# A two-layer graph attention network with normalisation, masks and residuals

A Trainium2 kernel in Tile, and a series of changes to it. Each change is traced through the code, then its result is given.

The kernel takes two graphs at a time (`G = 2`), each with 128 nodes and 512 features, and works through `NP` such pairs. Layer 0 normalises and rectifies `x` on the vector and scalar engines, transposes it so that features lie on partitions, and multiplies it by `wk` and by two columns formed from `wv0` and `aw` with a seven-product Strassen scheme on the tensor engine, with partial results in the eight PSUM banks `a1` to `e2`. Setup loads the weights, transposes `wqk`, and forms the layer-1 score matrix in `set1`. Layer 1 then reloads intermediate results from DRAM and treats two pairs at a time. The scheduler derives waits from reads and writes of tiles, while `behind`, `ordered` and `tc.issue_after` add issue order on one engine.

## The inputs

The reference program's inputs, by name, type and shape:

~~~text
x: float32 [128, 128, 512]
adj: float32 [128, 128, 128]
nodemask: float32 [128, 128]
L0_gnn_Wv: float32 [512, 512]
L0_gnn_bv: float32 [512]
L0_gnn_aw: float32 [1024, 1]
L0_gnn_ab: float32 [1]
L0_gnn_Wk: float32 [3, 512, 512]
L0_gnn_bk: float32 [3, 512]
L1_gnn_Wqk: float32 [512, 1024]
L1_gnn_Wv: float32 [512, 512]
~~~

## The kernel

This version passes the check below. Parts that the changes do not touch are left out, as marked.

~~~python
from contextlib import ExitStack
from functools import partial
import concourse.bass as bass
import concourse.tile as tile
from concourse import mybir
from concourse.masks import make_identity
from concourse._compat import with_exitstack
FP = mybir.dt.float32
AF = mybir.ActivationFunctionType
OP = mybir.AluOpType
AX = mybir.AxisListType
@with_exitstack
def kernel_body(
    ctx: ExitStack,
    tc: tile.TileContext,
    x: bass.AP,
    adj: bass.AP,
    nodemask: bass.AP,
    wv0: bass.AP,
    bv0: bass.AP,
    aw: bass.AP,
    ab: bass.AP,
# ... lines 23 to 27 left out
):
    nc = tc.nc
    B, N, D = x.shape
    K = wk.shape[0]
    P = 128
    DC = D // P
    HC = DC // 2
    HD = D // 2
    G = 2
    S32 = 32
    Q = P // S32
    NP = B // G
    EPS = 1e-5
    W2 = HD + 1
    WP = W2 + 3
    assert N == P and B <= P and B % G == 0 and D == 4 * P and K == 3
    NQ = NP // 2
    assert NP % 2 == 0
    const = ctx.enter_context(tc.tile_pool(name="const", bufs=1))
    small = ctx.enter_context(tc.tile_pool(name="small", bufs=3))
    psum = ctx.enter_context(tc.tile_pool(name="psum", bufs=1, space=bass.MemoryType.PSUM))
    dram = ctx.enter_context(tc.tile_pool(name="dram", bufs=3, space=bass.MemoryType.DRAM))
    kept = ctx.enter_context(tc.tile_pool(name="kept", bufs=1))
    layer0 = ExitStack()
    wpool = layer0.enter_context(tc.tile_pool(name="weights0", bufs=1))
    loads = layer0.enter_context(tc.tile_pool(name="loads", bufs=4))
    lefts = layer0.enter_context(tc.tile_pool(name="lefts", bufs=3))
    front = layer0.enter_context(tc.tile_pool(name="front", bufs=2))
    prep_ctx = ExitStack()
    prep = prep_ctx.enter_context(tc.tile_pool(name="prep", bufs=1, side="right"))
    setup_ctx = ExitStack()
    setup = setup_ctx.enter_context(tc.tile_pool(name="setup", bufs=1, side="right"))
    done = {}
    a1, b1, c1, e1, a2, b2, c2, e2 = (psum.tile([P, D], FP, name=n) for n in
                                      ("a1", "b1", "c1", "e1", "a2", "b2", "c2", "e2"))
    set1, set2 = (a1, b1, c1, e1), (a2, b2, c2, e2)
    def behind(what, op, *args, **how):
        with tc.issue_after(done[what]):
            return op(*args, **how)
    def ordered(op, *args, **how):
        with tc.issue_after(done["mm"]):
            done["mm"] = op(*args, **how).ins
    def bcast(ap, offset, n):
        return bass.AP(tensor=ap.tensor, offset=ap.offset + offset, ap=[[0, P], [1, n]])
    xg, ag, agb = {}, {}, {}
    def load_x(p, queue=nc.sync):
        xg[p] = loads.tile([P, G, D], FP, name="xg")
        queue.dma_start(xg[p], x[p * G:(p + 1) * G].rearrange("b n d -> n b d"))
    def load_adj(p):
        s = slice(p * G, (p + 1) * G)
        ag[p] = loads.tile([P, G, N], FP, name="ag", bufs=3)
        nc.sync.dma_start(ag[p], adj[s].rearrange("b n m -> n b m"))
        agb[p] = loads.tile([P, G, Q, S32], FP, name="agb", bufs=2)
        v = adj[s].rearrange("g (q b) (c i) -> c b (g q) i", b=S32, i=S32)
        for c in range(Q):
            nc.gpsimd.dma_start(agb[p][c * S32:(c + 1) * S32].rearrange("p g q i -> p (g q) i"), v[c])
    nc.scalar.preload_act_table_set("natural_log_exp_and_others")
    n2 = DC * 2 * W2
    w2 = kept.tile([P, n2 + 4 * HC * WP], FP, name="w2")
    r2 = w2[:, :n2].rearrange("p (c o) -> p c o", c=DC)
    t2 = w2[:, n2:].rearrange("p (t c o) -> p t c o", t=4, c=HC)[:, :, :, :W2]
    r10 = wpool.tile([P, DC, 2, D], FP, name="r10")
    t10 = wpool.tile([P, 4, HC, D], FP, name="t10")
    rl = prep.tile([P, DC, 2, D], FP, name="rl")
    tl = prep.tile([P, 4, HC, D], FP, name="tl")
    wqk_sb = tl.rearrange("p t c o -> p (t c o)").rearrange("p (c o) -> p c o", c=DC)
    wv0_sb = t10[:, :2].rearrange("p t c o -> p (t c) o")
    wqt = setup.tile([P, DC, Q, DC, S32], FP, name="wqt")
    wkt = setup.tile([P, DC, D], FP, name="wkt")
    aw_bc = setup.tile([P, 2, D], FP, name="aw_bc")
    awj = setup.tile([P, S32], FP, name="awj")
    bkj = setup.tile([P, 2, S32], FP, name="bkj")
    awt = setup.tile([P, S32], FP, name="awt")
    bkt = setup.tile([P, 2, S32], FP, name="bkt")
    nm = setup.tile([B, N], FP, name="nm")
    ab_bc = setup.tile([P, 1], FP, name="ab_bc")
    awc = setup.tile([P, 2, DC], FP, name="awc")
    bvc = setup.tile([P, DC], FP, name="bvc")
    load_x(0)
    for c in range(DC):
        nc.sync.dma_start(wqk_sb[:, c], wqk[c * P:(c + 1) * P])
    load_x(1)
    def blocks32(ap, offset, times, n):
        return bass.AP(tensor=ap.tensor, offset=ap.offset + offset, ap=[[0, times], [S32, n], [1, S32]])
    nc.scalar.dma_start(awj, blocks32(aw, 0, Q, S32))
    nc.gpsimd.dma_start(nm, nodemask)
    nc.gpsimd.dma_start(bkj[:, 0], blocks32(bk, 0, Q, S32))
    nc.gpsimd.dma_start(bkj[:, 1], blocks32(bk, 2 * D, 2 * Q, D // S32))
    ident = const.tile([P, P], FP, name="ident")
    make_identity(nc, ident)
    eps = const.tile([P, 1], FP, name="eps")
    nc.vector.memset(eps, EPS)
    ones = const.tile([P, P], FP, name="ones")
    nc.vector.memset(ones, 1.0)
    bias_a = wpool.tile([P, 2, HD], FP, name="bias_a")
    bias_e = wpool.tile([P, 2, HD], FP, name="bias_e")
    nc.gpsimd.memset(bias_a[:, 0], 0.0)
    nc.gpsimd.memset(bias_e[:, 0], 0.0)
    wcols = [const.tile([P, S32], FP, name=f"wcol{i}") for i in range(3)]
    for t in wcols:
        nc.gpsimd.memset(t, 0.0)
    def rows(dst, w, chunks=range(DC), queue=nc.sync):
        for c in chunks:
            queue.dma_start(dst[c * S32:(c + 1) * S32],
                              w[c * P:(c + 1) * P].rearrange("(f a) o -> a f o", a=S32))
    gate = setup.tile([P, 1], FP, name="gate")
    done["gate"] = nc.gpsimd.tensor_copy(gate, wqk_sb[:, 2, :1]).ins
    weights0 = [(wv0_sb, wv0), (r2[:, :, 1:1 + D], wk[2])] + [(r10[:, :, k], wk[1 - k]) for k in range(2)]
    for dst, w in weights0:
        nc.sync.dma_start(dst, w.rearrange("(f p) o -> p f o", p=P))
    with tc.issue_after(done["gate"]):
        nc.gpsimd.dma_start(bvc, bv0.rearrange("(p c) -> p c", c=DC))
        nc.gpsimd.dma_start(awc, aw.rearrange("(a p c) o -> p a (c o)", a=2, c=DC))
        done["gate"] = nc.gpsimd.dma_start(ab_bc, bcast(ab, 0, 1)).ins
        done["gate"] = nc.gpsimd.tensor_copy(gate, r2[:, DC - 1, D:1 + D]).ins
    load_x(2)
    def spread(dst, col):
        done["spread"] = nc.tensor.transpose(dst, col.to_broadcast([P, P]), ident).ins
    def combine_steps(r, t):
        def step(i, a, b):
            done["right"] = nc.vector.tensor_sub(t[i], a, b).ins
        return [partial(step, 0, r[0, 1], r[0, 0]), partial(step, 1, r[1, 1], t[0]),
                partial(step, 2, r[1, 1], r[0, 1]), partial(step, 3, r[1, 0], t[1])]
    def combined(r, t):
        return dict(zip((5, 6, 7, 4, 1, 2, 3), t + [r[0, 0], r[1, 0], r[1, 1]]))
    def combine(r, t):
        for step in combine_steps(r, t):
            step()
        return combined(r, t)
    def halves(r, n):
        return {(kh, nh): r[:, kh * HC:(kh + 1) * HC, ..., nh * n:(nh + 1) * n]
                for kh in range(2) for nh in range(2)}
    def pairs(t):
        return [t[:, i].rearrange("p c (k o) -> p c k o", k=2) for i in range(4)]
    cz = const.tile([P, 1], FP, name="cz")
    maskT = const.tile([P, B], FP, name="maskT")
    wscale = const.tile([P, B], FP, name="wscale")
    def warm_whole(bank):
        with tc.issue_after(done["mm"]):
            done["mm"] = nc.tensor.matmul(bank.rearrange("p (k n) -> p k n", n=P), ones,
                                          ones[:, None, :].to_broadcast([P, D // P, P]), start=True, stop=True).ins
    def warm(times, bank, start=True):
        for _ in range(times):
            with tc.issue_after(done["mm"]) if "mm" in done else ExitStack():
                done["mm"] = nc.tensor.matmul(bank[:, :P], ones, ones, start=start, stop=True,
                                              skip_group_check=True).ins
    def over_partitions(dst, col, n):
        return nc.vector.transpose(dst.rearrange("p (j r) -> p j r", r=S32), col[:, :, None].to_broadcast([P, n, S32]))
    def attention_vector_columns():
        done["wk"] = behind("wk", nc.vector.transpose, awt, awj).ins
    def attention_vector(a):
        n = D // S32
        done["wk"] = behind("wk", over_partitions, aw_bc[:, a], awt[:, a * n:(a + 1) * n], n).ins
    def attention_columns():
        ucol = setup.tile([P, 2, DC], FP, name="ucol")
        for f in range(DC):
            for a in range(2):
                junk = front.tile([P, D], FP, name="junk", bufs=1)
                done["u"] = nc.vector.scalar_tensor_tensor(
                    junk, wv0_sb[:, f], 1.0, aw_bc[:, a, :], op0=OP.mult, op1=OP.mult, accum_out=ucol[:, a, f:f + 1]).ins
        for a in range(2):
            at = a * (W2 + HD)
            done["u"] = behind("u", nc.vector.tensor_copy, r2[:, :, at:at + 1], ucol[:, a, :, None]).ins
    ccol = small.tile([P, 2], FP, name="ccol", bufs=1)
    def constant_columns():
        for a in range(2):
            behind("right", nc.vector.scalar_tensor_tensor, awc[:, a], awc[:, a], 1.0, bvc, op0=OP.mult,
                   op1=OP.mult, accum_out=ccol[:, a:a + 1])
        done["right"] = behind("right", nc.vector.tensor_copy, c1[:, D - 1:], ab_bc).ins
    def attention_constant():
        for a in range(2):
            ordered(nc.tensor.matmul, c1[:, D - 1:], ones, ccol[:, a:a + 1], start=False, stop=(a == 1),
                    skip_group_check=True)
        nc.vector.tensor_copy(cz, c1[:, D - 1:])
    def masks():
        ordered(nc.tensor.transpose, c1[:, :B], nm, ident[:B, :B])
        nc.scalar.copy(maskT, c1[:, :B])
        nc.scalar.activation(wscale, maskT, AF.Copy, scale=float(D) ** -0.5)
    def bias_columns():
        n = HD // S32
        v = bkt[:, 0, :2 * n]
        behind("wk", nc.vector.transpose, bkt.rearrange("p s j -> p (s j)"), bkj.rearrange("p s r -> p (s r)"))
        nc.vector.tensor_add(v, v, bkt[:, 0, 2 * n:])
        nc.vector.tensor_add(v, v, bkt[:, 1, :2 * n])
        done["wk"] = nc.vector.tensor_sub(v[:, n:], v[:, n:], v[:, :n]).ins
    def bias():
        n = HD // S32
        for i, to in enumerate((bias_a, bias_e)):
            behind("wk", over_partitions, to[:, 1], bkt[:, 0, i * n:(i + 1) * n], n)
    def weights_transposed(chunks):
        banks = [a2, e2, a1, b1, c1, e1]
        for c in chunks:
            for a in range(2):
                bank = banks[(c * 2 + a) % len(banks)]
                pt = bank.rearrange("p (o i) -> p o i", o=DC)
                for o in range(DC):
                    at = a * D + o * P
                    ordered(nc.tensor.transpose, pt[:, o, :], wqk_sb[:, c, at:at + P], ident)
                if a:
                    done["wk"] = behind("wq" if c == HC else "wk", nc.scalar.copy if c == HC else nc.vector.tensor_copy, wkt[:, :, c * P:(c + 1) * P], pt).ins
                else:
                    done["wq"] = behind("wq", nc.scalar.copy, wqt[:, :, :, c, :], pt.rearrange("p o (f a) -> p o f a", f=Q)).ins
    def score_matrix(f):
        bank = set1[f]
        for o in range(DC):
            ordered(nc.tensor.matmul, bank, wqt[:, o, f].rearrange("p c a -> p (c a)"), wkt[:, o],
                    start=(o == 0), stop=(o == DC - 1))
        done["m"] = done["mm"]
        nc.scalar.copy(rl[:, f, 0], bank)
    def statistics(src, gate="warm", middle=None, last="aT"):
        mv = small.tile([P, G, 2], FP, name="mv")
        for j in range(G):
            st = small.tile([P, 6], FP, name="st")
            nc.vector.bn_stats(st, src[:, j, :])
            done["aggr"] = nc.vector.bn_aggr(mv[:, j, :], st).ins
        mean, var = mv[:, :, 0], mv[:, :, 1]
        r = small.tile([P, 6, G], FP, name="r")
        behind(gate, nc.scalar.activation, r[:, 0], var, AF.Ln, bias=eps)
        done["ln"] = nc.scalar.activation(r[:, 1], r[:, 0], AF.Exp, scale=-0.5).ins
        if middle:
            middle()
        behind(last if middle else "warm", nc.vector.tensor_mul, r[:, 2], r[:, 1], r[:, 1])
        nc.vector.scalar_tensor_tensor(r[:, 3], var, EPS, r[:, 2], op0=OP.add, op1=OP.mult)
        nc.vector.tensor_scalar(r[:, 4], r[:, 3], -0.5, 1.5, op0=OP.mult, op1=OP.add)
        rs = small.tile([P, 2, G], FP, name="rs")
        nc.vector.tensor_mul(rs[:, 0], r[:, 1], r[:, 4])
        done["rs"] = nc.vector.scalar_tensor_tensor(rs[:, 1], mean, -1.0, rs[:, 0], op0=OP.mult, op1=OP.mult).ins
        return rs
    def norm_relu(src, permuted=False, rs=None):
        rs = statistics(src) if rs is None else rs
        h = front.tile([P, G, D], FP, name="h")
        for j in range(G):
            to, at = h[:, j, :], src[:, j, :]
            if permuted:
                to, at = unpermuted(to), at.rearrange("p (c f a) -> p c f a", c=DC, f=Q)
            done["h"] = nc.scalar.activation(to, at, AF.Relu, bias=rs[:, 1, j:j + 1], scale=rs[:, 0, j:j + 1]).ins
        return h
    def unpermuted(h):
        return h.rearrange("p (f c a) -> p c f a", c=DC, f=Q)
    HV, LEFT, Y2, PZ, T, TT, X1, HV2, FW = ({} for _ in range(9))
    H2D, ATD, X1D = ([dram.tile(shape, FP, name=f"{name}{p}", bufs=1) for p in range(NP)]
                     for name, shape in (("h2d", [G, P, D]), ("atd", [P, G, N]), ("x1d", [G, P, D])))
    FD = [dram.tile([P, 8, G, HC, N], FP, name=f"fd{q}", bufs=1) for q in range(NQ)]
    FACTORS = (1, 5, 2, 6, 3, 7, 4)
    SLOT = {1: 0, 5: 1, 2: 2, 6: 3, 4: 5, 3: 6, 7: 7}
    L21 = 4
    def by_blocks(h, hd=None):
        hd = dram.tile([G, P, D], FP, name="hd") if hd is None else hd
        nc.sync.dma_start(hd.rearrange("g n d -> n g d"), h)
        hv = front.tile([P, G, Q, P], FP, name="hv")
        v = hd.rearrange("g (q b) (c i) -> c b (g q) i", b=S32, i=P)
        for c in range(DC):
            at = hv[c * S32:(c + 1) * S32].rearrange("p g q i -> p (g q) i")
            done["hv"] = nc.sync.dma_start(at, v[c]).ins
        return hv
    def transposed(hv, dst):
        for j in range(G):
            nc.vector.transpose(dst[:, j].rearrange("p f (n b) -> p f n b", n=Q),
                                hv[:, j].rearrange("p n (f a) -> p f n a", f=Q))
    def transposed_by_pe(h, dst, banks):
        for j in range(G):
            pt = banks[j].rearrange("p (f n) -> p f n", f=Q)
            for f in range(Q):
                ordered(nc.tensor.transpose, pt[:, f, :], h[:, j, f * P:(f + 1) * P], ident)
            (nc.vector.tensor_copy if j else nc.scalar.copy)(dst[:, j], pt)
    def left_sums(hT):
        blocks = {(j, kh): hT[:, j, kh * HC:(kh + 1) * HC].rearrange("p c n -> p (c n)")
                  for j in range(G) for kh in range(2)}
        s = lefts.tile([P, 4, HC * N], FP, name="sx")
        nc.vector.tensor_add(s[:, 0], blocks[1, 0], blocks[1, 1])
        nc.vector.tensor_sub(s[:, 1], s[:, 0], blocks[0, 0])
        nc.vector.tensor_sub(s[:, 2], blocks[0, 0], blocks[1, 0])
        done["left"] = nc.vector.tensor_sub(s[:, 3], blocks[0, 1], s[:, 1]).ins
        return dict(zip((5, 6, 7, 3, 1, 2, 4), [s[:, i] for i in range(4)] +
                        [blocks[0, 0], blocks[0, 1], blocks[1, 1]]))
    def strassen(banks, left, right, s, first, ends, steps={}, gate="warm", second="warm", seventh="warm"):
        w = right[1].shape[2:]
        a, b, c, e = (t[:, :w[0]] if len(w) == 1 else t for t in banks)
        def product(bank, i, start=False):
            if len(w) > 1:
                bank = bank.rearrange("p (k o) -> p k o", k=w[0])
            for k in range(HC):
                ordered(nc.tensor.matmul, bank, left[i][:, k * P:(k + 1) * P], right[i][:, k],
                        start=(start and k == 0), stop=(k == HC - 1), skip_group_check=True)
            if i in steps:
                steps[i]()
        product(a, 1, first)
        done["ba"] = behind(second, nc.scalar.copy, b, a).ins
        product(e, 5, first)
        done["s"] = behind(gate, nc.scalar.copy, s[:, 0], e).ins
        product(b, 6)
        done["u2"] = behind("s", nc.scalar.copy, c, b).ins
        product(a, 2)
        ends[0, 0](a)
        product(c, 7)
        done["s7"] = behind(seventh, nc.scalar.copy, s[:, 1], c).ins
        ends[1, 1](e, s[:, 1])
        product(b, 3)
        ends[0, 1](b, s[:, 0])
        product(c, 4)
        ends[1, 0](c)
    def norm0(p, rs=None):
        h = norm_relu(xg[p], True, rs)
        HV[p] = by_blocks(h)
    def begin(p):
        hT = lefts.tile([P, G, DC, N], FP, name="x")
        transposed(HV.pop(p), hT)
        LEFT[p] = left_sums(hT)
    def for_layer1(p):
        q, second = divmod(p, 2)
        if p == 0:
            FW[0] = left.tile([P, 8, G, HC, N], FP, name="fw")
        f = FW[0]
        blocks, hv = f[:, L21:SLOT[4] + 1] if second else f[:, 0:SLOT[2] + 1:2], HV2.pop(p)
        for j in range(G):
            for k in range(2):
                done["c12"] = nc.vector.transpose(blocks[:, k, j].rearrange("p f (n b) -> p f n b", n=Q),
                                                  hv[:, j].rearrange("p n (k f a) -> p k f n a", k=2, f=HC)[:, k]).ins
        if second:
            store_left(q, slice(SLOT[4], SLOT[4] + 1))
# ... lines 348 to 351 left out
    def store_left(q, slots):
        if q >= 0:
            done["fd"] = nc.gpsimd.dma_start(FD[q].rearrange("p o j k n -> p o (j k n)")[:, slots],
                                             FW[0].rearrange("p o j k n -> p o (j k n)")[:, slots]).ins
    def outer_left_sums():
# ... lines 357 to 362 left out
    def y2(p, steps={}, gate=None, after="ln"):
        add = partial(behind, gate, nc.vector.tensor_add) if gate else nc.vector.tensor_add
        y = Y2[p] = front.tile([P, G, 2, WP], FP, name="y2")[:, :, :, :W2]
        s = front.tile([P, 2, WP * 2], FP, name="s", bufs=1)[:, :, :W2]
        def y00(a):
            done["y00"] = behind(after if gate else "warm", nc.scalar.copy, y[:, 0, 0], a).ins
        def y10(c):
            done["y10"] = nc.scalar.copy(y[:, 1, 0], c).ins
        strassen(set2, LEFT[p], right2, s, True, {
            (0, 0): y00,
            (1, 1): lambda e, t: add(y[:, 1, 1], e, t),
            (0, 1): lambda b, t: add(y[:, 0, 1], b, t),
            (1, 0): y10}, steps, seventh="y00")
        if p > 1:
            t = small.tile([P, G, S32], FP, name="pzt", bufs=1)
            behind(gate or "warm", nc.vector.transpose, t, y[:, :, 0, :S32])
            d = dram.tile([G, Q, S32], FP, name="pzd")
            nc.gpsimd.dma_start(d.rearrange("g q b -> q g b"), t[::S32])
            PZ[p] = front.tile([P, G, N], FP, name="pz")
            done["pzq"] = nc.gpsimd.dma_start(PZ[p].rearrange("p g n -> p (g n)"), bcast(d, 0, G * N)).ins
        else:
            PZ[p] = a2[:, :G * N].rearrange("p (g n) -> p g n", g=G)
    def spread_columns(p):
        for j in range(G):
            spread(PZ[p][:, j, :], Y2[p][:, j, 0, :1])
    Z = {}
    def attention(p, early_work=None):
        attention_exp(p, early_work)
        attention_t(p)
        attention_adj(p)
    def attention_exp(p, early_work=None, gate="warm"):
        y, pz = Y2[p], PZ.pop(p)
        z = Z[p] = front.tile([P, G, N], FP, name="z", bufs=1)
# ... lines 396 to 403 left out
    def attention_adj(p):
        aT = front.tile([P, G, N], FP, name="aT", bufs=1)
# ... lines 406 to 410 left out
    def attention_t(p, gate="warm"):
        a, z = ag.pop(p), Z.pop(p)
        d = small.tile([P, 2, G], FP, name="d")
# ... lines 414 to 418 left out
        t = T[p] = front.tile([P, G, N], FP, name="t", bufs=1)
# ... lines 420 to 422 left out
    TV = {}
    def t_by_blocks(p):
        t, td = T.pop(p), dram.tile([G, P, N], FP, name="td")
        done["td"] = nc.sync.dma_start(td.rearrange("g n m -> n g m"), t).ins
        tv = front.tile([P, D], FP, name="junk", bufs=1)[:, :G * N].rearrange("p (g q i) -> p g q i", g=G, q=Q)
# ... lines 428 to 431 left out
    def t_from_blocks(p):
        tt = TT[p] = front.tile([P, G, N], FP, name="tt", bufs=1)
        done["tt"] = behind("e", nc.vector.transpose, tt.rearrange("p g n -> p (g n)"),
                            TV.pop(p).rearrange("p g q i -> p (g q i)")).ins
    MASKED = {}
    def masked(p, gate):
        aT = MASKED.pop(p)
        for j in range(G):
            b = p * G + j
            behind(gate, nc.scalar.activation, aT[:, j, :], aT[:, j, :], AF.Copy, scale=maskT[:, b:b + 1])
        nc.sync.dma_start(ATD[p], aT)
    def t_transposed(p):
        t, tt = T.pop(p), front.tile([P, G, N], FP, name="tt", bufs=1)
# ... lines 445 to 448 left out
        TT[p] = tt
    def seed_a():
        nc.scalar.copy(a1, bias_a.rearrange("p k o -> p (k o)"))
    def seed_e():
        nc.scalar.copy(e1, bias_e.rearrange("p k o -> p (k o)"))
    def bias_last(bank, bias):
        part = bank[:, HD:]
        nc.vector.tensor_add(part, part, bias[:, 1])
    def own_set(p):
        return set2 if p == NP - 1 else set1
    def blocks1(p):
        a, b, c, e = own_set(p)
        return [(0, 0, a), (1, 1, e), (0, 1, b), (1, 0, c)]
    def y10(p, steps):
        s = front.tile([P, 2, WP * 2], FP, name="s", bufs=1)[:, :, :D]
        def end12(b, t):
            done["c12"] = behind("tt" if 1 < p < NP - 1 else "rs" if p else "t", nc.vector.tensor_add, b, b, t).ins
# ... lines 466 to 481 left out
    def inner(p):
        y = Y2.pop(p)
        z = front.tile([P, G, 2, HD], FP, name="zz", bufs=1)
# ... lines 485 to 489 left out
    def outer(p, z):
        tt, xs = TT.pop(p), xg.pop(p)
        hb = X1[p] = front.tile([P, G, D], FP, name="x1")
# ... lines 493 to 510 left out
    RS2 = {}
    def norm2_statistics(p, gate="u2", middle=None):
        RS2[p] = statistics(X1[p], gate, middle)
        done["rs2"] = done["rs"]
    rightl = {}
    RWD = {o: dram.tile([P, 7, HD], FP, name=f"rwd{o}", bufs=1) for o in FACTORS}
    FIRST = 1 + 2 * DC
    LAST = FIRST + 4 * len(FACTORS)
    PIECES = [(o, slice(i, 7 if i == 5 else i + 1)) for o in FACTORS[:4] for i in range(6)]
    OUTER = ({(kh, k): rl[:, kh * HC:(kh + 1) * HC, k] for kh in range(2) for k in range(2)}, [tl[:, i] for i in range(4)])
    STAGED = {}
    def prepare(o, i, stage):
        r = {(k, h): rightl[o][:, k, h * HD:(h + 1) * HD] for k in range(2) for h in range(2)}
        if i == 0:
            STAGED[o] = stage.tile([P, 4, HD], FP, name="stage")
        t = STAGED[o]
        def store():
            behind("pzq", nc.gpsimd.dma_start, RWD[o][:, i], t[:, i])
            if i < 3:
                behind("pzq", nc.gpsimd.dma_start, RWD[o][:, 4 + i], r[((0, 0), (1, 0), (1, 1))[i]])
        return combine_steps(r, [t[:, j] for j in range(4)])[i:i + 1], store
    INNER = {5: 0, 6: 1, 7: 2, 3: 3}
    RIGHT = {5: 0, 6: 1, 7: 2, 4: 3, 1: 4, 2: 5, 3: 6}
    F, IN, H2, AT = {}, {}, {}, {}
    def put(engine, op, *args, **how):
        if engine in done:
            with tc.issue_after(done[engine]):
                done[engine] = op(*args, **how).ins
        else:
            done[engine] = op(*args, **how).ins
    def dve(op, *args, **how):
        put("dve", op, *args, **how)
    def act(op, *args, **how):
        put("act", op, *args, **how)
    def pool(op, *args, **how):
        put("pool", op, *args, **how)
    def sync(*args):
        put("sync", nc.sync.dma_start, *args)
    def swdge(*args, **how):
        put("pool", nc.gpsimd.dma_start, *args, **how)
    def load_left(q, load, halves=(0, 1)):
        if q not in F:
            F[q] = f0 if q % 2 == 0 else back[2].tile([P, 8, G, HC, N], FP, name="f")
        for i in halves:
            half = slice(SLOT[4] if i else 0, 8 if i else L21)
            load(F[q][:, half].rearrange("p o j k n -> p (o j k n)"),
                 FD[q][:, half].rearrange("p o j k n -> p (o j k n)"))
    def inner_sums(q, factors, space=None):
        first, n = min(SLOT[o] for o in factors), len(factors)
        v = F[q][:, first:first + n]
        s = early.tile([P, 4, n, N], FP, name=f"in{first}") if space is None else space.rearrange(
            "p o j k n -> p (o j k n)")[:, :4 * n * N].rearrange("p (i o n) -> p i o n", i=4, o=n)
        b = {(j, k): v[:, :, j, k] for j in range(G) for k in range(2)}
        for o in factors:
            IN[q, o] = s[:, :, SLOT[o] - first]
        return [lambda: dve(nc.vector.tensor_add, s[:, 0], b[1, 0], b[1, 1]),
                lambda: dve(nc.vector.tensor_sub, s[:, 1], s[:, 0], b[0, 0]),
                lambda: dve(nc.vector.tensor_sub, s[:, 2], b[0, 0], b[1, 0]),
                lambda: dve(nc.vector.tensor_sub, s[:, 3], b[0, 1], s[:, 1])]
    warm(7, e2)
    warm_whole(b2)
    done["warm"] = done["mm"]
    h0_rs = statistics(xg[0])
    done["wk"], done["wq"] = done["rs"], done["ln"]
    weights_transposed(range(1))
    h0 = behind("wq", norm_relu, xg[0], rs=h0_rs)
    done["wq"] = done["h"]
    attention_vector_columns()
    attention_vector(0)
    warm_whole(c2)
    weights_transposed(range(1, 2))
    attention_vector(1)
    bias_columns()
    warm(2, b2, False)
    weights_transposed(range(2, 3))
    warm(2, b2, False)
    weights_transposed(range(3, 4))
    hT0 = lefts.tile([P, G, DC, N], FP, name="x")
    transposed_by_pe(h0, hT0, (a1, b1))
    masks()
    bias()
    rs1 = behind("wk", statistics, xg[1], "wq")
    LEFT[0] = left_sums(hT0)
    behind("left", attention_columns)
    for p in range(2):
        behind("gate", load_adj, p)
    for f in range(Q):
        score_matrix(f)
    behind("wq", norm0, 1, rs1)
    with tc.issue_after(done["u"]):
        right2 = combine(halves(r2, W2), [t2[:, i] for i in range(4)])
    constant_columns()
    with tc.issue_after(done["right"]):
        right10 = combine(halves(r10, HD), pairs(t10))
    with tc.issue_after(done["right"]), tc.issue_after(done["m"]):
        y2(0, {7: attention_constant})
        seed_a()
        seed_e()
        spread_columns(0)
        attention(0)
    with tc.issue_after(done["hv"]):
        load_x(3)
        load_adj(2)
    RS0 = {}
    for p in range(NP):
        weights, weights_end = [], None
        if DC < p <= 2 * DC:
            weights = combine_steps(*OUTER)[p - DC - 1:p - DC]
            weights_end = lambda: rightl.update(combined(*OUTER))
        elif FIRST <= p < LAST:
            o, i = divmod(p - FIRST, 4)
            weights, weights_end = prepare(FACTORS[o], i, stage)
        def between():
            if p == 0:
                RS0[2] = behind("t", statistics, xg[2])
                behind("rs", begin, 1)
                return
            if p + 2 < NP:
                behind("t", begin, p + 2)
            if p + 3 < NP:
                RS0[p + 3] = behind("left", statistics, xg[p + 3],
                                    middle=(lambda: [behind("aggr", step) for step in weights]) if weights else None, last="right")
        if p == NP - 1:
            behind("aggr", attention_t, p)
        def norms():
            at = p + 3 if p else 2
            if at < NP:
                behind("s7", norm0, at, RS0.pop(at))
        steps = {1: between, 3: norms}
        if p in T:
# ... lines 641 to 674 left out
        if p == 0:
            setup_ctx.close()
            left = layer0.enter_context(tc.tile_pool(name="left", bufs=1))
            stage_ctx = ExitStack()
            stage = stage_ctx.enter_context(tc.tile_pool(name="stage", bufs=2, side="right"))
        if p + 2 < NP:
            def ahead():
                attention_exp(p + 1, gate="aggr")
                attention_adj(p + 1)
            def statistics_and_ahead():
                norm2_statistics(p, middle=ahead)
                attention_t(p + 1, "rs2")
                t_by_blocks(p + 1)
# ... lines 688 to 696 left out
        if p == LAST:
            stage_ctx.close()
            prep_ctx.close()
            early = ctx.enter_context(tc.tile_pool(name="early", bufs=1, side="right"))
            RW = {o: early.tile([P, 7, HD], FP, name=f"rw{o}") for o in FACTORS[:4]}
    def left1(q, o, i):
        if i in INNER:
            return IN[q, o][:, INNER[i]]
        j, k = {1: (0, 0), 2: (0, 1), 4: (1, 1)}[i]
        return F[q][:, SLOT[o], j, k]
    C, W, PW, S = {}, {}, {}, {}
    layer0.close()
    back = [ctx.enter_context(tc.tile_pool(name=f"back{i}", bufs=1)) for i in range(4)]
    def begin_quad(q):
        S[q] = [back[0].tile([P, 2, D], FP, name=f"s{i}") for i in (1, 2)]
        C[q] = back[3 if q % 3 else 0].tile([P, 4, G, 2, HD], FP, name="c", bufs=2 if q % 3 else 1)
        W[q] = wcols[q % 3]
    def load_rest(q, load):
        H2[q] = back[2 + q % 2].tile([P, 2, G, D], FP, name="h2")
        AT[q] = back[3 * (q % 2)].tile([P, 2, G, N], FP, name="at")
# ... lines 717 to 722 left out
    for o in FACTORS[4:]:
        RW[o] = back[1].tile([P, 7, HD], FP, name=f"rw{o}")
        swdge(RW[o], RWD[o])
    load_left(1, swdge)
    F[NQ - 1] = back[3].tile([P, 8, G, HC, N], FP, name="f31")
    def load_blocks(p):
        at = F[NQ - 1][:, 6:8].rearrange("p o j k n -> p o (j k n)")
        v = H2D[p].rearrange("g (q b) (c i) -> c b (g q) i", b=S32, i=P)
        for c in range(DC):
            sync(at[c * S32:(c + 1) * S32].rearrange("p g (q i) -> p (g q) i", q=Q), v[c])
        return at.rearrange("p g (q i) -> p g q i", q=Q)
# ... lines 734 to 736 left out
        def one(k, j):
            dve(nc.vector.transpose, blocks[:, k, j].rearrange("p f (n b) -> p f n b", n=Q),
                hv[:, j].rearrange("p n (k f a) -> p k f n a", k=2, f=HC)[:, k])
        return [partial(one, k, j) for j in range(G) for k in range(2)]
    def last_left_sums():
        fv = F[NQ - 1].rearrange("p o j k n -> p o (j k n)")
        at = {o: fv[:, i] for o, i in SLOT.items()}
        return [lambda: dve(nc.vector.tensor_add, at[5], fv[:, L21], at[4]),
                lambda: dve(nc.vector.tensor_sub, at[6], at[5], at[1]),
                lambda: dve(nc.vector.tensor_sub, at[7], at[1], fv[:, L21]),
                lambda: dve(nc.vector.tensor_sub, at[3], at[2], at[6])]
    def copy(to, at):
        act(nc.scalar.copy, to, at)
    def one_round(q, banks, factors, s, ends, direct=False, early=None):
        n = len(factors)
        a, b, c, e = (t[:, :n * HD] for t in banks)
        s = s[:, :, :n * HD]
        v = [t.rearrange("p (s d) -> p s d", s=n) for t in (a, b, c, e)]
        sv = s.rearrange("p k (s d) -> p k s d", s=n)
        def product(bank, i, start=False):
            for at, o in enumerate(factors):
                ordered(nc.tensor.matmul, bank[:, at * HD:(at + 1) * HD], left1(q, o, i), RW[o][:, RIGHT[i]],
                        start=start and at == 0, stop=True, skip_group_check=True)
        def p1():
            product(a, 1, True)
            copy(b, a)
        def p5():
            product(e, 5, True)
            if early:
                early(v[3])
            else:
                copy(s[:, 0], e)
        def p6():
            product(b, 6)
            copy(c, b)
        def p2():
            product(a, 2)
            ends[0, 0](v[0])
# ... lines 775 to 783 left out
        def p3():
            product(b, 3)
            if early:
                ends[0, 1](v[1])
            else:
                ends[0, 1](v[1], sv[:, 0])
        def p4():
            product(c, 4)
            ends[1, 0](v[2])
        return [p1, p5, p6, p2, p7, p3, p4]
    def plain_ends(to):
        return {(0, 0): lambda a: copy(to(0, 0), a),
                (1, 1): lambda e, t: dve(nc.vector.tensor_add, to(1, 1), e, t),
                (0, 1): lambda b, t: dve(nc.vector.tensor_add, to(0, 1), b, t),
                (1, 0): lambda c: copy(to(1, 0), c)}
    def adding_ends(to, other, last=False):
        def one(i, j):
            return lambda a: dve(nc.vector.tensor_add, to(i, j), a, other(i, j))
# ... lines 802 to 810 left out
    def together(first, second, work={}):
        for i, steps in enumerate(zip(first, second)):
            for step in steps:
                step()
            if i in work:
                work[i]()
    def peaks(w, pw, at=0):
        w = w[:, :6 * 2 * G].rearrange("p (k g) -> p k g", g=2 * G)
        n = pw.shape[1]
        peak = small.tile([P, n], FP, name=f"peak{n}")
# ... lines 821 to 824 left out
    def exp(v, pw, peak, j):
        ej = back[3].tile([P, N], FP, name="ej", bufs=2)
        act(nc.scalar.activation, ej, pw[:, j, :], AF.Exp, bias=peak[:, j:j + 1], accum_out=v[:, 2, j:j + 1])
    def exp_own(v, pw, peak):
        act(nc.scalar.activation, v[:, 4], v[:, 3], AF.Exp)
    def factors(v, pw, peak):
        dve(nc.vector.reciprocal, v[:, 5], v[:, 2])
        dve(nc.vector.tensor_mul, v[:, 3], v[:, 4], v[:, 5])
    def scale(q, pair, j):
        v = C[q][:, pair, j].rearrange("p h d -> p (h d)")
        at = 3 * 2 * G + pair * G + j
        act(nc.scalar.activation, v, v, AF.Copy, scale=W[q][:, at:at + 1])
    def spread_scores(col):
        t = small.tile([P, S32], FP, name="pwt", bufs=1)
        dve(nc.vector.transpose, t, col)
        d = dram.tile([S32, Q, S32], FP, name="pwd")
        sync(d.rearrange("g q b -> q g b"), t)
        dst = back[3].tile([P, 2 * G, N], FP, name="pw")
        sync(dst.rearrange("p g n -> p (g n)"), bcast(d, 0, 2 * G * N))
        return dst
    def scores(q, pair, y):
        for j in range(G):
            junk = back[0].tile([P, D], FP, name="junk")
# ... lines 848 to 851 left out
    def values(q, pair):
        return C[q][:, pair].rearrange("p j h d -> p j (h d)")
    def add_x1(q, pair):
        swdge(values(q, pair), X1D[2 * q + pair].rearrange("g n d -> n g d"), accum_op=OP.add)
    def store(q, pair):
        p = 2 * q + pair
        sync(out[p * G:(p + 1) * G].rearrange("b n d -> n b d"), values(q, pair))
    AGG = {}
    def aggregate(q):
        AGG[q] = back[0].tile([P, 2, G, D], FP, name="agg")
        for i, bank in enumerate((a1, a2, e1, e2)):
            pair, j = divmod(i, 2)
            ordered(nc.tensor.matmul, bank, AT[q][:, pair, j], H2[q][:, pair, j], start=True, stop=True)
            copy(AGG[q][:, pair, j], bank)
    def outer(q, i):
        return C[q][:, i].rearrange("p j h d -> p (j h d)")
# ... lines 868 to 876 left out
    def last_block(q):
        behind = IN[q + 1, LATE[0]][:, 3, :1] if q + 2 < NQ else W[q][:, 2 * G - 1:2 * G]
        pool(nc.gpsimd.tensor_copy, gate, behind)
        pool(nc.gpsimd.tensor_add, outer(q, 1), outer(q, 3), outer(q, 1))
    def work(*steps):
        def all():
            for step in steps:
                step()
        return all
    def nothing():
        pass
    EARLY, LATE = FACTORS[:4], FACTORS[4:]
    gate = small.tile([P, 1], FP, name="gate", bufs=1)
    sums = inner_sums(0, LATE)
    for q in range(NQ - 1):
# ... lines 892 to 940 left out
        if q == NQ - 2:
            del hooks[5], hooks[6]
            sums = inner_sums(NQ - 1, LATE, back[2].tile([P, 8, G, HC, N], FP, name="f"))
# ... lines 944 to 957 left out
    x1 = back[2].tile([P, 2, G, D], FP, name="h2")
# ... lines 959 to 963 left out
    def c_(k, i, j):
        return c[:, k, i, j]
    def in_place(to):
        return lambda bank: dve(nc.vector.tensor_add, to, bank, to)
    def first_copied(i, j):
        def end(bank):
            copy(c_(0, i, j), bank[:, 0])
            dve(nc.vector.tensor_add, c_(2, i, j), bank[:, 1], c_(0, i, j))
        return end
    def first_added(i, j):
        def end(bank, t):
            dve(nc.vector.tensor_add, c[:, 0:3:2, i, j], bank, t)
            dve(nc.vector.tensor_add, c_(2, i, j), c_(2, i, j), c_(0, i, j))
        return end
    def second_chained(i, j):
        def end(bank):
            dve(nc.vector.tensor_add, c_(1, i, j), bank[:, 0], c_(0, i, j))
            dve(nc.vector.tensor_add, c_(3, i, j), bank[:, 1], c_(1, i, j))
        return end
    def second_added(i, j):
        def end(bank, t):
            in_place(c[:, 1::2, i, j])(bank)
            in_place(c_(3, i, j))(bank[:, 0])
        return end
    def second_p5():
        t = s2[:, 0].rearrange("p (k d) -> p k d", k=2)
        pool(nc.gpsimd.tensor_add, c[:, 1, :, 1], c[:, 0, :, 1], t[:, 0:1].to_broadcast([P, G, HD]))
        pool(nc.gpsimd.tensor_add, c[:, 3, :, 1], c[:, 1, :, 1], t[:, 1:2].to_broadcast([P, G, HD]))
# ... lines 992 to 995 left out
    def a_h2(g):
        pair, j = divmod(g, 2)
        bank = (a2, e2, b2, c2)[g]
        ordered(nc.tensor.matmul, bank, AT[q][:, pair, j], H2[q][:, pair, j], start=True, stop=True)
        if pair:
            copy(AGG[q][:, j], bank)
    def spread_columns_of(w, bank, at, n):
        spread = bank[:, :n * N] if n > G else bank[:, HD:]
        spread = spread.rearrange("p (g n) -> p g n", g=n)
        for j in range(n):
            ordered(nc.tensor.transpose, spread[:, j], w[:, at + j:at + j + 1].to_broadcast([P, P]), ident)
        return peaks(w, spread, at)
    AGG[q] = back[0].tile([P, G, D], FP, name="agg")
    def score(pair, j, y):
        junk = back[0].tile([P, D], FP, name="junk")
        b, at = (2 * q + pair) * G + j, pair * G + j
        dve(nc.vector.scalar_tensor_tensor, junk, AGG[q][:, j] if pair else (a2, e2)[j], wscale[:, b:b + 1],
            y[:, j].rearrange("p h d -> p (h d)"), op0=OP.mult, op1=OP.mult, accum_out=W[q][:, at:at + 1])
    def steps(*order):
        for round, i in order:
            round[i]()
# ... lines 1017 to 1055 left out
    def on_s7(i, j):
        return lambda bank: dve(nc.vector.tensor_add, c[:, 0:1, i, j], bank, c[:, 3:4, i, j])
    def both(i, j):
        to = c[:, 1::2, i, j]
        return lambda bank, *t: dve(nc.vector.tensor_add, to, bank.to_broadcast([P, 2, HD]), to)
    def p5_of_r5(k):
        pool(nc.gpsimd.tensor_add, c[:, k, :, 1], c[:, k, :, 1], s1[:, 0:1, :HD].to_broadcast([P, G, HD]))
# ... lines 1063 to 1066 left out
    def seeded(i, j):
        return lambda bank, *t: ordered(nc.tensor.matmul, bank[:, 0], ident, c_(1, i, j), start=False, stop=True,
                                        skip_group_check=True)
    r3 = one_round(q, set1, (3,), s1, {(0, 0): seeded(0, 0), (0, 1): seeded(0, 1), (1, 0): seeded(1, 0),
                                       (1, 1): lambda bank: in_place(c_(1, 1, 1))(bank[:, 0])},
                   early=lambda e: in_place(c[:, 1, :, 1])(e.to_broadcast([P, G, HD])))
    def finish(pair, j, queue, *halves):
        r, at = x1[:, pair, j], 3 * 2 * G + pair * G + j
        for half, v in halves or [(slice(0, D), c[:, 2 * pair + 1, j].rearrange("p h d -> p (h d)"))]:
            dve(nc.vector.scalar_tensor_tensor, r[:, half], v, W[q][:, at:at + 1], r[:, half], op0=OP.mult, op1=OP.add)
        queue.dma_start(out[(2 * q + pair) * G + j], r)
# ... lines 1078 to 1107 left out
_INS = ['x', 'adj', 'nodemask', 'L0_gnn_Wv', 'L0_gnn_bv', 'L0_gnn_aw', 'L0_gnn_ab', 'L0_gnn_Wk',
        'L0_gnn_bk', 'L1_gnn_Wqk', 'L1_gnn_Wv']
def kernel(**inputs):
# ... lines 1111 to 1117 left out
    for name in _INS:
        a = _np.ascontiguousarray(inputs[name])
        arrays[f"in_{name}_dram"] = a
        args.append(nc.dram_tensor(f"in_{name}_dram", a.shape, _mybir.dt.from_np(a.dtype), kind="ExternalInput").ap())
    args.append(nc.dram_tensor("out_0_dram", inputs['x'].shape, _mybir.dt.float32, kind="ExternalOutput").ap())
# ... lines 1123 to 1127 left out
~~~

## The check

Each version is built for the chip and then run in the instruction-level simulator with its race detector on. The run must end, and the outputs must be finite and agree with the reference within bounds. A version can fail by a data race (a PSUM bank conflict among them), a semaphore race, a deadlock, NaN or inf, wrong values, a read of memory that it has not written, or a refusal by the build. The simulator fills memory that was never written with NaN and refuses most reads of bytes that still belong to an earlier tile. Tile gives a tile its slot at its first write; tiles of one tag take their slots in the order in which the code first writes them, while other ready work may be reordered; a deadlock over slots is found when the kernel is built.

## Change 1, to the kernel above

~~~diff
--- before.py
+++ after.py
@@ -127,19 +127,22 @@
     for t in wcols:
         nc.gpsimd.memset(t, 0.0)
     def rows(dst, w, chunks=range(DC), queue=nc.sync):
-        for c in chunks:
-            queue.dma_start(dst[c * S32:(c + 1) * S32],
-                              w[c * P:(c + 1) * P].rearrange("(f a) o -> a f o", a=S32))
+        for f in chunks:
+            queue.dma_start(dst[:, f], bass.AP(tensor=w.tensor, offset=w.offset + f * S32 * D,
+                                               ap=[[P * D, DC], [D, S32], [1, D]]))
     gate = setup.tile([P, 1], FP, name="gate")
     done["gate"] = nc.gpsimd.tensor_copy(gate, wqk_sb[:, 2, :1]).ins
     weights0 = [(wv0_sb, wv0), (r2[:, :, 1:1 + D], wk[2])] + [(r10[:, :, k], wk[1 - k]) for k in range(2)]
-    for dst, w in weights0:
-        nc.sync.dma_start(dst, w.rearrange("(f p) o -> p f o", p=P))
     with tc.issue_after(done["gate"]):
+        for dst, w in weights0[:2]:
+            rows(dst, w, range(HC, DC), nc.gpsimd)
         nc.gpsimd.dma_start(bvc, bv0.rearrange("(p c) -> p c", c=DC))
         nc.gpsimd.dma_start(awc, aw.rearrange("(a p c) o -> p a (c o)", a=2, c=DC))
-        done["gate"] = nc.gpsimd.dma_start(ab_bc, bcast(ab, 0, 1)).ins
-        done["gate"] = nc.gpsimd.tensor_copy(gate, r2[:, DC - 1, D:1 + D]).ins
+        nc.gpsimd.dma_start(ab_bc, bcast(ab, 0, 1))
+        for dst, w in weights0[2:]:
+            rows(dst, w, range(HC, DC), nc.gpsimd)
+    for dst, w in weights0:
+        rows(dst, w, range(HC))
     load_x(2)
     def spread(dst, col):
         done["spread"] = nc.tensor.transpose(dst, col.to_broadcast([P, P]), ident).ins
@@ -327,7 +330,7 @@
         product(c, 4)
         ends[1, 0](c)
     def norm0(p, rs=None):
-        h = norm_relu(xg[p], True, rs)
+        h = norm_relu(xg[p], rs=rs)
         HV[p] = by_blocks(h)
     def begin(p):
         hT = lefts.tile([P, G, DC, N], FP, name="x")
@@ -573,7 +576,7 @@
     h0_rs = statistics(xg[0])
     done["wk"], done["wq"] = done["rs"], done["ln"]
     weights_transposed(range(1))
-    h0 = behind("wq", norm_relu, xg[0], rs=h0_rs)
+    h0 = behind("wq", norm_relu, xg[0], True, h0_rs)
     done["wq"] = done["h"]
     attention_vector_columns()
     attention_vector(0)
@@ -593,7 +596,7 @@
     LEFT[0] = left_sums(hT0)
     behind("left", attention_columns)
     for p in range(2):
-        behind("gate", load_adj, p)
+        load_adj(p)
     for f in range(Q):
         score_matrix(f)
     behind("wq", norm0, 1, rs1)
~~~

The change makes `rows` load chunk by chunk, uses it for every `weights0` entry across two queues, moves the permuted `norm_relu` from `norm0` to `h0`, and drops the second gate. Two things are to be checked: whether `hT0` and `begin`'s `hT` both match the feature order of the weights, and whether the two queues fill all chunks before their readers.

`rows` reads with `ap=[[P * D, DC], [D, S32], [1, D]]` from offset `f * S32 * D`, so partition 32c + a of chunk f receives weight row 128c + 32f + a. With `True`, `norm_relu` stores feature 128c + 32f + a in column 128f + 32c + a of `h0`. `transposed_by_pe` moves column 128f + p to partition p of chunk f, so p = 32c + a holds feature 128c + 32f + a. For `norm0`, `by_blocks` and `transposed` move column 128c + 32f + a to partition 32c + a of chunk f, and the unpermuted column number is the feature. Both paths match the weights.

The gpsimd queue takes `range(HC, DC)`, chunks 2 and 3, and the sync queue takes `range(HC)`, chunks 0 and 1, for all four `weights0` entries: 16 transfers that leave no chunk out. `attention_columns` and `combine` are traced later, so each read waits for the writes it overlaps. `load_adj` fills tiles of its own, two calls against three `ag` and two `agb` slots, so it needs no gate.

Verdict: it passes the check.

Result: the version passed the check.

## Change 2, on top of change 1

~~~diff
--- before.py
+++ after.py
@@ -576,7 +576,7 @@
     h0_rs = statistics(xg[0])
     done["wk"], done["wq"] = done["rs"], done["ln"]
     weights_transposed(range(1))
-    h0 = behind("wq", norm_relu, xg[0], True, h0_rs)
+    h0 = behind("wq", norm_relu, xg[0], rs=h0_rs)
     done["wq"] = done["h"]
     attention_vector_columns()
     attention_vector(0)
~~~

The change calls `norm_relu` for `h0` without the permuted write, so `h0` keeps the feature order of `xg[0]`. Two things are to be checked: whether each partition and chunk that `transposed_by_pe` writes into `hT0` holds the feature whose weight row `rows` puts there, and whether `LEFT[0]` follows the same feature order as the later `LEFT[p]` that share `right2`.

Without `permuted`, column k of `h0` is feature k. `transposed_by_pe` transposes `h[:, j, f * P:(f + 1) * P]` into `pt[:, f, :]`, so partition 32c + a of chunk f in `hT0` holds feature 128f + 32c + a. `rows` puts weight row 128c + 32f + a on that partition and chunk. On partition 32 of chunk 0 (c = 1, a = 0, f = 0), feature 32 meets weight row 128. The two numbers agree only where c = f, which is 4 of 16 blocks, or 128 of 512 features.

`begin` builds the later `LEFT[p]` from `norm0`, whose unpermuted column 128c + 32f + a reaches partition 32c + a of chunk f through `by_blocks` and `transposed`. That is the order of `rows`, so those pairs are right, and `LEFT[0]` alone differs. `strassen` contracts `left[i][:, k * P:(k + 1) * P]` with `right[i][:, k]` partition by partition, and `y2(0, ...)` uses the same `right2`. For 384 features of graphs 0 and 1 the wrong weight row is multiplied, and their outputs are wrong.

Verdict: it gives wrong values.

Result: the version gave wrong values.

~~~text
output 0 (128, 128, 512): relative error 2.702e-02 (under 2e-2 is asked for); farthest at (0, 107, 90): -1.4233179092407227 for 0.051944535225629807
~~~

## Change 3, on top of change 1

~~~diff
--- before.py
+++ after.py
@@ -103,10 +103,14 @@
     ab_bc = setup.tile([P, 1], FP, name="ab_bc")
     awc = setup.tile([P, 2, DC], FP, name="awc")
     bvc = setup.tile([P, DC], FP, name="bvc")
+    for oh in range(2):
+        for ch in range(2):
+            part = [bass.AP(tensor=wqk.tensor, offset=wqk.offset + (ch * HC + c) * P * 2 * D + oh * HD,
+                            ap=[[2 * D, P], [D, 2], [1, HD]]) for c in range(HC)]
+            for c in range(HC):
+                nc.sync.dma_start(wqk_sb[:, ch * HC + c].rearrange("p (a o) -> p a o", a=2)[:, :, oh * HD:(oh + 1) * HD],
+                                  part[c])
     load_x(0)
-    for c in range(DC):
-        nc.sync.dma_start(wqk_sb[:, c], wqk[c * P:(c + 1) * P])
-    load_x(1)
     def blocks32(ap, offset, times, n):
         return bass.AP(tensor=ap.tensor, offset=ap.offset + offset, ap=[[0, times], [S32, n], [1, S32]])
     nc.scalar.dma_start(awj, blocks32(aw, 0, Q, S32))
@@ -131,17 +135,19 @@
             queue.dma_start(dst[:, f], bass.AP(tensor=w.tensor, offset=w.offset + f * S32 * D,
                                                ap=[[P * D, DC], [D, S32], [1, D]]))
     gate = setup.tile([P, 1], FP, name="gate")
-    done["gate"] = nc.gpsimd.tensor_copy(gate, wqk_sb[:, 2, :1]).ins
     weights0 = [(wv0_sb, wv0), (r2[:, :, 1:1 + D], wk[2])] + [(r10[:, :, k], wk[1 - k]) for k in range(2)]
+    for dst, w in weights0[:2]:
+        rows(dst, w)
+        if dst is wv0_sb:
+            load_x(1)
+    done["gate"] = nc.gpsimd.tensor_copy(gate, wv0_sb[:, DC - 1, :1]).ins
     with tc.issue_after(done["gate"]):
-        for dst, w in weights0[:2]:
+        for dst, w in weights0[2:]:
             rows(dst, w, range(HC, DC), nc.gpsimd)
         nc.gpsimd.dma_start(bvc, bv0.rearrange("(p c) -> p c", c=DC))
         nc.gpsimd.dma_start(awc, aw.rearrange("(a p c) o -> p a (c o)", a=2, c=DC))
         nc.gpsimd.dma_start(ab_bc, bcast(ab, 0, 1))
-        for dst, w in weights0[2:]:
-            rows(dst, w, range(HC, DC), nc.gpsimd)
-    for dst, w in weights0:
+    for dst, w in weights0[2:]:
         rows(dst, w, range(HC))
     load_x(2)
     def spread(dst, col):
@@ -217,26 +223,31 @@
         n = HD // S32
         for i, to in enumerate((bias_a, bias_e)):
             behind("wk", over_partitions, to[:, 1], bkt[:, 0, i * n:(i + 1) * n], n)
-    def weights_transposed(chunks):
-        banks = [a2, e2, a1, b1, c1, e1]
-        for c in chunks:
-            for a in range(2):
-                bank = banks[(c * 2 + a) % len(banks)]
-                pt = bank.rearrange("p (o i) -> p o i", o=DC)
-                for o in range(DC):
-                    at = a * D + o * P
-                    ordered(nc.tensor.transpose, pt[:, o, :], wqk_sb[:, c, at:at + P], ident)
-                if a:
-                    done["wk"] = behind("wq" if c == HC else "wk", nc.scalar.copy if c == HC else nc.vector.tensor_copy, wkt[:, :, c * P:(c + 1) * P], pt).ins
-                else:
-                    done["wq"] = behind("wq", nc.scalar.copy, wqt[:, :, :, c, :], pt.rearrange("p o (f a) -> p o f a", f=Q)).ins
-    def score_matrix(f):
+    def weights_transposed(ch, oh, banks):
+        for a, bank in enumerate(banks):
+            pt = bank.rearrange("p (k n) -> p k n", n=P)
+            for c in range(HC):
+                for o in range(HC):
+                    at = a * D + (oh * HC + o) * P
+                    ordered(nc.tensor.transpose, pt[:, o * HC + c if a else c * HC + o, :],
+                            wqk_sb[:, ch * HC + c, at:at + P], ident)
+            if a:
+                done["wk"] = behind("wk", nc.vector.tensor_copy,
+                                    wkt[:, oh * HC:(oh + 1) * HC, ch * HD:(ch + 1) * HD],
+                                    bank.rearrange("p (o n) -> p o n", o=HC)).ins
+            else:
+                done["wq"] = behind("wq", nc.scalar.copy,
+                                    wqt[:, oh * HC:(oh + 1) * HC].rearrange("p o f c a -> p (o f) c a")[
+                                        :, :, ch * HC:(ch + 1) * HC],
+                                    bank.rearrange("p (c o a) -> p o c a", c=HC, a=S32)).ins
+    def score_matrix(f, oh):
         bank = set1[f]
-        for o in range(DC):
+        for o in range(oh * HC, (oh + 1) * HC):
             ordered(nc.tensor.matmul, bank, wqt[:, o, f].rearrange("p c a -> p (c a)"), wkt[:, o],
-                    start=(o == 0), stop=(o == DC - 1))
+                    start=(o == 0), stop=(o == DC - 1), skip_group_check=True)
         done["m"] = done["mm"]
-        nc.scalar.copy(rl[:, f, 0], bank)
+        if oh:
+            done["wq"] = behind("wq", nc.scalar.copy, rl[:, f, 0], bank).ins
     def statistics(src, gate="warm", middle=None, last="aT"):
         mv = small.tile([P, G, 2], FP, name="mv")
         for j in range(G):
@@ -570,35 +581,37 @@
                 lambda: dve(nc.vector.tensor_sub, s[:, 1], s[:, 0], b[0, 0]),
                 lambda: dve(nc.vector.tensor_sub, s[:, 2], b[0, 0], b[1, 0]),
                 lambda: dve(nc.vector.tensor_sub, s[:, 3], b[0, 1], s[:, 1])]
-    warm(7, e2)
+    warm(1, e2)
     warm_whole(b2)
-    done["warm"] = done["mm"]
+    warm_whole(c2)
+    done["warm"] = done["wk"] = done["wq"] = done["mm"]
+    weights_transposed(0, 0, (a2, e2))
+    weights_transposed(1, 0, (c1, e1))
+    attention_vector_columns()
+    attention_vector(0)
+    weights_transposed(0, 1, (a2, e2))
+    attention_vector(1)
+    score_matrix(0, 0)
+    masks()
+    score_matrix(1, 0)
+    weights_transposed(1, 1, (a2, e2))
     h0_rs = statistics(xg[0])
-    done["wk"], done["wq"] = done["rs"], done["ln"]
-    weights_transposed(range(1))
+    score_matrix(2, 0)
+    score_matrix(3, 0)
     h0 = behind("wq", norm_relu, xg[0], True, h0_rs)
     done["wq"] = done["h"]
-    attention_vector_columns()
-    attention_vector(0)
-    warm_whole(c2)
-    weights_transposed(range(1, 2))
-    attention_vector(1)
-    bias_columns()
-    warm(2, b2, False)
-    weights_transposed(range(2, 3))
-    warm(2, b2, False)
-    weights_transposed(range(3, 4))
+    score_matrix(0, 1)
     hT0 = lefts.tile([P, G, DC, N], FP, name="x")
-    transposed_by_pe(h0, hT0, (a1, b1))
-    masks()
+    transposed_by_pe(h0, hT0, (a2, e2))
+    behind("wk", attention_columns)
+    LEFT[0] = behind("u", left_sums, hT0)
+    behind("left", bias_columns)
     bias()
     rs1 = behind("wk", statistics, xg[1], "wq")
-    LEFT[0] = left_sums(hT0)
-    behind("left", attention_columns)
     for p in range(2):
         load_adj(p)
-    for f in range(Q):
-        score_matrix(f)
+    for f in range(1, Q):
+        score_matrix(f, 1)
     behind("wq", norm0, 1, rs1)
     with tc.issue_after(done["u"]):
         right2 = combine(halves(r2, W2), [t2[:, i] for i in range(4)])
~~~

The change loads `wqk` in column halves, splits `weights_transposed` and `score_matrix` into matching halves, and reorders the setup loads and work around them. Two things are to be checked: whether the partial sums that `score_matrix(f, 0)` leaves in `set1` stay intact until `score_matrix(f, 1)`, and whether `weights_transposed` puts every block of `wqt` and `wkt` where `score_matrix` reads it.

`score_matrix(f, 0)` issues o = 0 and 1 into `set1[f]`, with `start` only at o = 0, and `score_matrix(f, 1)` adds o = 2 and 3. `weights_transposed(1, 0, (c1, e1))` and `masks()`, which use `c1` and `e1`, come before the first products in those banks. `weights_transposed(1, 1, (a2, e2))` and `transposed_by_pe(h0, hT0, (a2, e2))` stay out of `set1`, and `constant_columns` touches `c1` after the last half. The Trainium skill's PSUM page limits the clearing by a first matmul to its own 2 KiB bank, so a start in another bank leaves these sums accumulating.

For a = 1, block `o * HC + c` holds column block o of row chunk c, and the copy writes it to `wkt` at o + 2·oh, columns 256·ch + 128c onward. For a = 0, block `c * HC + o` splits as 256c + 128o + 32f + a, and the copy puts it at `wqt` index (2·oh + o, f, 2·ch + c, a). `score_matrix` reads exactly `wqt[:, o, f]` and `wkt[:, o]`, and both row halves of an `oh` precede its products.

Verdict: it passes the check.

Result: the version passed the check.

## Change 4, on top of change 3

~~~diff
--- before.py
+++ after.py
@@ -103,14 +103,10 @@
     ab_bc = setup.tile([P, 1], FP, name="ab_bc")
     awc = setup.tile([P, 2, DC], FP, name="awc")
     bvc = setup.tile([P, DC], FP, name="bvc")
-    for oh in range(2):
-        for ch in range(2):
-            part = [bass.AP(tensor=wqk.tensor, offset=wqk.offset + (ch * HC + c) * P * 2 * D + oh * HD,
-                            ap=[[2 * D, P], [D, 2], [1, HD]]) for c in range(HC)]
-            for c in range(HC):
-                nc.sync.dma_start(wqk_sb[:, ch * HC + c].rearrange("p (a o) -> p a o", a=2)[:, :, oh * HD:(oh + 1) * HD],
-                                  part[c])
     load_x(0)
+    for c in range(DC):
+        nc.sync.dma_start(wqk_sb[:, c], wqk[c * P:(c + 1) * P])
+    load_x(1)
     def blocks32(ap, offset, times, n):
         return bass.AP(tensor=ap.tensor, offset=ap.offset + offset, ap=[[0, times], [S32, n], [1, S32]])
     nc.scalar.dma_start(awj, blocks32(aw, 0, Q, S32))
~~~

The change loads `wqk_sb` in four whole row chunks after `load_x(0)` again, and adds a `load_x(1)` there while the one in the `weights0` loop stays. Two things are to be checked: whether the `xg` tag's four slots admit both tiles made for `xg[1]` and the later loads, and whether `wqk_sb` holds the same elements where `weights_transposed` reads them.

`load_x` makes a new `xg` tile at each call and stores it in `xg[p]`. Up to `load_x(3)` the tiles are those of `load_x(0)`, `load_x(1)` twice, `load_x(2)` and `load_x(3)`: five tiles for the four slots of `loads`. The second `load_x(1)` replaces the dictionary entry, so the first tile has its own transfer as only accessor and is released when that transfer has landed. The fifth tile takes the freed slot and waits for no later reader. From then on four tiles are live, those of `xg[0]` to `xg[3]`, and `statistics(xg[1], ...)` reads the second copy, which holds the same graphs.

The restored loop writes `wqk[c * P:(c + 1) * P]` to `wqk_sb[:, c]`, all 1024 columns of four chunks. Partition p of chunk c holds row 128c + p, with column k at position k. `weights_transposed` reads `wqk_sb[:, ch * HC + c, at:at + P]` with `at = a * D + (oh * HC + o) * P`, a plain row and column address. Each transpose therefore waits for its chunk and finds the same elements there.

Verdict: it passes the check.

Result: the version passed the check.

## Change 5, on top of change 3

~~~diff
--- before.py
+++ after.py
@@ -135,6 +135,7 @@
             queue.dma_start(dst[:, f], bass.AP(tensor=w.tensor, offset=w.offset + f * S32 * D,
                                                ap=[[P * D, DC], [D, S32], [1, D]]))
     gate = setup.tile([P, 1], FP, name="gate")
+    done["gate"] = nc.gpsimd.tensor_copy(gate, wv0_sb[:, DC - 1, :1]).ins
     weights0 = [(wv0_sb, wv0), (r2[:, :, 1:1 + D], wk[2])] + [(r10[:, :, k], wk[1 - k]) for k in range(2)]
     for dst, w in weights0[:2]:
         rows(dst, w)
~~~

The change adds a second `tensor_copy` from `wv0_sb[:, DC - 1, :1]` into `gate`, placed ahead of the `rows` calls that load `weights0`. Two things are to be checked: whether the bytes of `wv0_sb` that the added copy reads have been written by then, and whether `done["gate"]` still names the copy that the later `nc.gpsimd` loads must follow.

`wv0_sb` is a view of `t10[:, :2]`, and `wv0_sb[:, DC - 1, :1]` is its fourth chunk, one element on each of 128 partitions. The tile `t10` is made in `wpool` earlier in setup, and the first writes into it are the `rows(dst, w)` transfers of the loop below. The added copy is traced before them. Dependencies follow trace order, so the transfer of chunk 3 waits behind the read, and no reordering can bring it ahead of it. The copy reads 128 elements that nothing has written, and the simulator refuses the read.

`done["gate"]` is assigned again after the loop by the copy that was there already, so the gpsimd loads under `tc.issue_after(done["gate"])` still follow a copy that waits for chunk 3 of `wv0`. That place holds.

On a chip the early copy would carry stale bytes into `gate`, which the second copy overwrites in full, and `wv0_sb` itself would be unharmed. The simulator's rule alone is broken, and that ends the run.

Verdict: it reads memory that it has not written, or goes out of bounds.

Result: the version read memory that it had not written, or went out of bounds.

~~~text
RuntimeError: Attempt to read data for sbuf tensor t10_98 (id: 8) accessed memory that's uninitialized
~~~

## Change 6, to the kernel above

~~~diff
--- before.py
+++ after.py
@@ -133,13 +133,16 @@
     gate = setup.tile([P, 1], FP, name="gate")
     done["gate"] = nc.gpsimd.tensor_copy(gate, wqk_sb[:, 2, :1]).ins
     weights0 = [(wv0_sb, wv0), (r2[:, :, 1:1 + D], wk[2])] + [(r10[:, :, k], wk[1 - k]) for k in range(2)]
-    for dst, w in weights0:
-        nc.sync.dma_start(dst, w.rearrange("(f p) o -> p f o", p=P))
     with tc.issue_after(done["gate"]):
+        for dst, w in weights0[:2]:
+            rows(dst, w, range(HC, DC), nc.gpsimd)
         nc.gpsimd.dma_start(bvc, bv0.rearrange("(p c) -> p c", c=DC))
         nc.gpsimd.dma_start(awc, aw.rearrange("(a p c) o -> p a (c o)", a=2, c=DC))
-        done["gate"] = nc.gpsimd.dma_start(ab_bc, bcast(ab, 0, 1)).ins
-        done["gate"] = nc.gpsimd.tensor_copy(gate, r2[:, DC - 1, D:1 + D]).ins
+        nc.gpsimd.dma_start(ab_bc, bcast(ab, 0, 1))
+        for dst, w in weights0[2:]:
+            rows(dst, w, range(HC, DC), nc.gpsimd)
+    for dst, w in weights0:
+        rows(dst, w, range(HC))
     load_x(2)
     def spread(dst, col):
         done["spread"] = nc.tensor.transpose(dst, col.to_broadcast([P, P]), ident).ins
~~~

The change loads all of `weights0` through the existing `rows`, split between the gpsimd and sync queues, and drops the second `gate` copy. Two things are to be checked: whether the row order that `rows` gives `wv0_sb`, `r2` and `r10` matches the feature order of `hT0` and `begin`'s `hT`, and whether `load_adj` is correctly ordered behind the remaining `done["gate"]`.

The existing `rows` copies `w[c * P:(c + 1) * P].rearrange("(f a) o -> a f o", a=S32)` to partitions 32c to 32c + 31, so partition 32c + a of chunk f receives weight row 128c + 32f + a. `range(HC)` and `range(HC, DC)` cover all 128 partitions. `h0` is unpermuted, and `transposed_by_pe` puts feature 128f + 32c + a on that partition and chunk. `norm0` permutes: column 128c + 32f + a of its `h` holds feature 128f + 32c + a, and `by_blocks` with `transposed` moves that column to partition 32c + a of chunk f. Both left sides agree with each other and disagree with the weights. On partition 32 of chunk 0, feature 32 meets weight row 128. Only blocks with c = f agree, 128 of 512 features.

`done["gate"]` now names the copy from `wqk_sb[:, 2, :1]`, traced earlier on gpsimd. `behind("gate", load_adj, p)` queues the gpsimd loads of `agb` after it, which is sound. The row order decides: `strassen` contracts partition by partition, and the products of every pair are wrong.

Verdict: it gives wrong values.

Result: the version gave wrong values.

~~~text
output 0 (128, 128, 512): relative error 2.164e-01 (under 2e-2 is asked for); farthest at (51, 26, 304): 2.477240800857544 for 0.6650888919830322
~~~

## Change 7, on top of change 1

~~~diff
--- before.py
+++ after.py
@@ -330,7 +330,7 @@
         product(c, 4)
         ends[1, 0](c)
     def norm0(p, rs=None):
-        h = norm_relu(xg[p], rs=rs)
+        h = norm_relu(xg[p], True, rs)
         HV[p] = by_blocks(h)
     def begin(p):
         hT = lefts.tile([P, G, DC, N], FP, name="x")
~~~

The change makes `norm0` call `norm_relu` with the permuted write, as `h0` already does. Two things are to be checked: whether the feature order that `by_blocks` and `transposed` then give `hT` in `begin` matches the weight rows that `rows` loads, and whether `LEFT[p]` built by `begin` agrees in feature order with `LEFT[0]` built through `transposed_by_pe`.

With `True`, `norm_relu` stores feature 128c + 32f + a in column 128f + 32c + a, so column 128c + 32f + a holds feature 128f + 32c + a. `by_blocks` brings columns 128c to 128c + 127 to partitions 32c to 32c + 31, and `transposed` turns 32 by 32 blocks, which moves column 128c + 32f + a to partition 32c + a of chunk f. `hT` therefore holds feature 128f + 32c + a there, while `rows` put weight row 128c + 32f + a there. On partition 32 of chunk 0, feature 32 meets row 128. The numbers agree only for c = f, 128 of 512 features.

`LEFT[0]` takes the other path. `transposed_by_pe` moves column 128f + 32c + a of the permuted `h0` to partition 32c + a of chunk f, and that column holds feature 128c + 32f + a, the row that `rows` loaded. Pair 0 is right. Every pair from 1 to `NP - 1` passes through `norm0` and `begin`, and `strassen` contracts its `LEFT[p]` with the shared `right2`, so 384 features meet wrong rows and those outputs are wrong.

Verdict: it gives wrong values.

Result: the version gave wrong values.

~~~text
output 0 (128, 128, 512): relative error 2.147e-01 (under 2e-2 is asked for); farthest at (51, 26, 304): 2.477240800857544 for 0.6650888919830322
~~~
